# A change to a kernel

A Trainium2 kernel in raw Bass. Each change is traced through the code before it is run; then its result is given, and at the end why.

## The inputs

From the reference program:

~~~python
kernel_name = 'mk_cond_seq_d4_seqx_r4_3f8c28'
~~~

The reference program's inputs, by name, type and shape:

~~~text
x: float32 [64, 64, 256]
cond_1024: float32 [64, 256]
mask_BxS_bk1: bool [64, 64]
L0_cond_norm1_w: float32 [256]
L0_cond_film1_w: float32 [256, 512]
L0_cond_film1_b: float32 [512]
L0_cond_q_w: float32 [256, 256]
L0_cond_q_b: float32 [256]
L0_cond_k_w: float32 [256, 256]
L0_cond_k_b: float32 [256]
L0_cond_v_w: float32 [256, 256]
L0_cond_v_b: float32 [256]
L0_cond_proj_w: float32 [256, 256]
L0_cond_proj_b: float32 [256]
L0_cond_norm2_w: float32 [256]
L0_cond_film2_w: float32 [256, 512]
L0_cond_film2_b: float32 [512]
L0_cond_mlp_w1: float32 [256, 1024]
L0_cond_mlp_b1: float32 [1024]
L0_cond_mlp_w2: float32 [1024, 256]
L0_cond_mlp_b2: float32 [256]
L1_cond_g1: float32 [256]
L1_cond_g2: float32 [256]
L1_cond_w_qkv: float32 [256, 768]
L1_cond_b_qkv: float32 [768]
L1_cond_w_ao: float32 [256, 256]
L1_cond_b_ao: float32 [256]
L1_cond_w_fc: float32 [256, 2048]
L1_cond_b_fc: float32 [2048]
L1_cond_w_fo: float32 [1024, 256]
L1_cond_b_fo: float32 [256]
L1_cond_w_t1: float32 [256, 512]
L1_cond_b_t1: float32 [512]
L1_cond_w_t2: float32 [256, 1024]
L1_cond_b_t2: float32 [1024]
L2_cond_W_mod: float32 [256, 1536]
L2_cond_b_mod: float32 [1536]
L2_cond_W_qkv: float32 [256, 3072]
L2_cond_W_out: float32 [1024, 256]
L2_cond_b_out: float32 [256]
L2_cond_W1: float32 [256, 1024]
L2_cond_b1: float32 [1024]
L2_cond_W2: float32 [1024, 256]
L2_cond_b2: float32 [256]
L3_cond_qkv_w: float32 [768, 256]
L3_cond_qkv_b: float32 [768]
L3_cond_proj_w: float32 [256, 256]
L3_cond_proj_b: float32 [256]
L3_cond_fc1_w: float32 [1024, 256]
L3_cond_fc1_b: float32 [1024]
L3_cond_fc2_w: float32 [256, 1024]
L3_cond_fc2_b: float32 [256]
L3_cond_ada_w: float32 [1536, 256]
L3_cond_ada_b: float32 [1536]
~~~

## The kernel

This version passes the check below. Parts that the changes do not touch are left out, as marked.

~~~python
from contextlib import ExitStack
import numpy as np
import concourse.bass as bass
from concourse import mybir
ALU = mybir.AluOpType
ACT = mybir.ActivationFunctionType
AX = mybir.AxisListType
F32 = mybir.dt.float32
F32R = mybir.dt.float32r
U8 = mybir.dt.uint8
P = 128
S = 64
D = 256
DC = D // P
BLK = 512
SEQ = BLK // S
TILES = BLK // P
PAIRS = 8
HID = 8
HW = 17
MASKED = 4e9
CREDIT = 2
PHASES = [(kind, layer) for layer in range(4) for kind in ("attn", "mlp")]
UP = {("attn", 0): DC * 768, ("mlp", 0): DC * 1024, ("attn", 1): DC * 1280, ("mlp", 1): DC * 2048,
      ("attn", 2): DC * 3072, ("mlp", 2): DC * 1024, ("attn", 3): DC * 768, ("mlp", 3): DC * 1024}
DOWN = {(kind, layer): (8 if kind == "mlp" or layer == 2 else 2) * D for kind, layer in PHASES}
EPS = (1e-6, float(np.finfo(np.float32).eps), 1e-5, 1e-6)
SCORE_SCALE = (1 / 16, 1 / 4, 1 / 8, 1 / 4)
MOD = {("attn", 0): (0, 2, None), ("mlp", 0): (4, 6, None), ("attn", 1): (10, 8, None), ("mlp", 1): (14, 12, None),
       ("attn", 2): (18, 16, 20), ("mlp", 2): (24, 22, 26), ("attn", 3): (30, 28, 32), ("mlp", 3): (36, 34, 38)}
MODS = 40
MOD_COLS = {"film": DC * 1024, "t1": DC * 512, "mod2": DC * 1536, "mod3": DC * 1536, "t2": DC * 1024}
VEC = {}
# ... lines 34 to 40 left out
VECS = sum(n for _, n in VEC.values())
def order_of(kind, layer):
    prev = lambda s, k=0: (s, k, -1)
    own = lambda s, k=0: (s, k, 0)
    nxt = lambda s, k=0: (s, k, 1)
# ... lines 46 to 48 left out
                own("up", 6), own("down", 4), nxt("split"), own("up", 7), own("down", 5), own("down", 6),
                nxt("up", 0), own("down", 7), nxt("up", 1)]
    if layer == 0:
        return [own("scores"), nxt("stats"), own("v", 0), own("even_out"), nxt("norm"), own("v", 1), prev("proj"),
                nxt("turn"), own("probs_t"), nxt("split"), prev("back"), nxt("q", 0), own("pv"),
                own("share"), nxt("q", 1), nxt("k", 0), nxt("k", 1)]
    if layer in (1, 3):
        return [own("scores", 0), prev("probs_t", 7), own("q", 1), own("q_out", 1), prev("pv", 6), own("share"), own("scores", 1), own("probs_t", 0), own("v", 0), prev("pv", 7), own("v_out", 0), own("v", 1), own("v_out", 1), nxt("stats"), own("scores", 2), own("probs_t", 1), prev("merge"), own("k", 1), own("k_out", 1), own("pv", 0), nxt("norm"), own("scores", 3), own("probs_t", 2), prev("proj"), own("pv", 1), nxt("turn"), own("scores", 4), own("probs_t", 3), prev("back"), own("pv", 2), nxt("split"), own("scores", 5), own("probs_t", 4), own("pv", 3), nxt("k", 0), nxt("k_out", 0), own("scores", 6), own("probs_t", 5), own("pv", 4), nxt("q", 0), nxt("q_out", 0), own("scores", 7), own("probs_t", 6), own("pv", 5)]
    body = [prev("even_out", 7), own("scores", 0), own("q", 1), prev("pv", 6), own("k", 1), prev("pv2", 6),
            prev("probs_t", 7), own("v", 0), prev("proj", 5), prev("pv", 7), own("v", 1), prev("pv2", 7),
            own("even_out", 0), own("scores", 1), own("v", 2), own("v", 3), prev("proj", 6), own("probs_t", 0),
            own("q", 2), own("share"), own("k", 2), own("v", 4), prev("proj", 7), own("v", 5), own("v", 6),
            prev("back"), own("v", 7)]
    for p in range(2, PAIRS):
        body += [own("even_out", p - 1), own("scores", p)]
        if p < 7:
            body += [own("q", p + 1), own("pv", p - 2), own("k", p + 1), own("pv2", p - 2), own("probs_t", p - 1)]
        else:
            body += [own("pv", 5), nxt("q", 0), own("pv2", 5), nxt("k", 0), own("probs_t", 6)]
        body += {3: [nxt("stats")], 4: [nxt("norm")], 6: [nxt("turn"), nxt("split")]}.get(p, [])
        body += [own("proj", p - 3)] if p >= 3 else []
    return body
TABLE_AFTER = [("v", 0), ("v", 1), ("proj", 0), ("back", 0), ("pv", 0), ("share", 0)]
TABLE_BANKS = (3, 5)
W0_PARTS = 4
def fills_of(kind, layer):
    body = order_of(kind, layer)
    fills = [("turn", 0), ("turn", 1)]
    for off in (1, 0, -1):
        for s, k, o in body:
            if o == off and s in ("q", "k", "v"):
                fills += [(s, k)] * (2 if layer == 1 and s != "v" else 1)
    return fills
def counts_of(kind, layer):
    c = dict(stats_raw=1, stats=1, mean_sq=1 if layer < 2 else 0, rstd_in=1, rstd=1, normed=1, eps_added=1, modded=2,
             h_hi=2, h=2, out_rows=2, x_done=1)
    if kind == "mlp":
        n = HID * (2 if layer == 1 else 1)
        c.update({"a_full0": 1, "a_full1": 1, "a_free0": 1, "a_free1": 1,
                  "s_full0": n // 2, "s_full1": n // 2, "s_free0": n // 2, "s_free1": n // 2,
                  "hid32": HID, "hid_hi": HID, "hid": HID, "down": HID, "gate_in": HID if layer == 1 else 0,
                  "back": 1})
        return c
    fills = {0: 8, 1: 12, 2: 26, 3: 8}[layer] // 2
    c.update({"a_full0": fills, "a_full1": fills, "a_free0": fills, "a_free1": fills})
    n = 1 if layer == 0 else PAIRS
    c.update({"s_full0": n - n // 2, "s_full1": n // 2, "s_free0": n - n // 2, "s_free1": n // 2,
              "row_max": n, "shifted": n * (2 if layer == 0 else 1), "probs": n, "t_full": n, "probs_t": n})
    if layer in (0, 2):
        c.update(row_sum=n, row_inv=n, even=n)
    if layer == 0:
        c.update(q=2, k=2, v=2, w_full=3, w_free=1, att_hi=2, att=2)
    if layer in (1, 3):
        c.update(o_full=n, o_inv=n // 2, o_free=n // 2, q=2 * 2, k=4 * 2, v=2 * 2, q32=2, w_full=3, w_free=1, att_hi=2, att=2)
    if layer == 1:
        c.update(rot_a=4, rot_b=4, k32=2)
    if layer == 3:
        c.update(masked=n)
    if layer == 2:
        c.update(q=n, k=n, v=8, pv1=n, o_full=n, o_free=n, att_hi=n, att=n, proj=n, w_full=1)
    return c
NAMES = sorted({name for ph in PHASES for name in counts_of(*ph)})
def build(nc, x_in, cond_in, mask_k_in, mask_q_in, vec_in, modw_in, weights_in, out, phases=len(PHASES)):
    batch = cond_in.shape[2]
    blocks = batch // SEQ
    tiles = blocks * TILES
    before = {name: [0] for name in NAMES}
    for ph in range(len(PHASES)):
        for name in NAMES:
            before[name].append(before[name][-1] + blocks * counts_of(*PHASES[ph]).get(name, 0))
    def n_at(name, ph, b, k):
        return b * counts_of(*PHASES[ph]).get(name, 0) + (CREDIT + before[name][ph] + k)
    with ExitStack() as ctx:
        sem = {name: ctx.enter_context(nc.semaphore(name)) for name in NAMES}
        x_loaded = ctx.enter_context(nc.semaphore("x_loaded"))
        vec_loaded = ctx.enter_context(nc.semaphore("vec_loaded"))
        modw_loaded = {name: ctx.enter_context(nc.semaphore(f"modw_{name}_loaded")) for name in MOD_COLS}
        w0_staged = ctx.enter_context(nc.semaphore("w0_staged"))
        w0_hi_done = ctx.enter_context(nc.semaphore("w0_hi_done"))
        w0_ready = ctx.enter_context(nc.semaphore("w0_ready"))
        t1_ready = ctx.enter_context(nc.semaphore("t1_ready"))
        mask_loaded = ctx.enter_context(nc.semaphore("mask_loaded"))
        w_staged = ctx.enter_context(nc.semaphore("w_staged"))
        w_hi_done = ctx.enter_context(nc.semaphore("w_hi_done"))
        w_ready = ctx.enter_context(nc.semaphore("w_ready"))
        consts_ready = ctx.enter_context(nc.semaphore("consts_ready"))
        prepared = ctx.enter_context(nc.semaphore("prepared"))
        mask_made = ctx.enter_context(nc.semaphore("mask_made"))
        mod_mm = ctx.enter_context(nc.semaphore("mod_mm"))
        mod_act = ctx.enter_context(nc.semaphore("mod_act"))
        mod_dve = ctx.enter_context(nc.semaphore("mod_dve"))
        waits_passed = ctx.enter_context(nc.semaphore("waits_passed"))
        stored = ctx.enter_context(nc.semaphore("stored"))
        at = [nc.sbuf_base + (-nc.sbuf_base) % 32]
        def place(name, shape, dt, where=None):
            size = int(np.prod(shape[1:])) * (1 if dt == U8 else 4)
            size += -size % 32
            offset = at[0] if where is None else where
            if where is None:
                at[0] += size
            assert offset + size <= nc.sbuf_usable_end, (name, offset, size)
            return nc.alloc_sbuf_tensor_at(name, shape, dt, offset=offset)
        xres = place("xres", [P, tiles, D], F32)
# ... lines 152 to 154 left out
        hm = place("hm", [P, DC, BLK], F32)
        h_hi = place("h_hi", [P, DC, BLK], F32R)
        h_lo = place("h_lo", [P, DC, BLK], F32R)
# ... lines 158 to 166 left out
        sm = place("sm", [P, 2, SEQ], F32)
        ri = place("ri", [P, 2, SEQ], F32)
        mask_q8 = place("mask_q8", [P, batch], U8)
        work = at[0]
        pb = place("pb", [P, 2, BLK], F32)
        pt = place("pt", [P, 2, BLK], F32)
        at_hi = place("at_hi", [P, 2, BLK], F32R)
# ... lines 174 to 184 left out
        w_hi, w_lo = [], []
        for ph, (kind, layer) in enumerate(PHASES):
# ... lines 187 to 206 left out
        w0_staged_sb = place("w0_staged_sb", [P, UP["attn", 0] + DOWN["attn", 0]], F32, free)
# ... lines 208 to 211 left out
        psum = ctx.enter_context(nc.psum_tensor("psum", [P, 8, 512], F32))
        A_BANK, S_BANK, T_BANK, O_BANK, W_BANK = 0, 2, 4, 5, 6
        acc_a = [psum[:, A_BANK + i, :] for i in range(2)]
        scores = [psum[:, S_BANK + i, :] for i in range(2)]
# ... lines 216 to 219 left out
        def col(name, k=0, n=1):
            o = VEC[name][0] + k
            return vec[:, o:o + n]
        ident = col("ident", 0, P)
        def by_seq(ap):
            return ap.rearrange("p (b k) -> p b k", k=S)
        def over_tokens(per_seq):
            return per_seq.unsqueeze(2).to_broadcast([per_seq.shape[0], per_seq.shape[1], S])
        def modulation(slot, c, b):
            return over_tokens(mod[:, slot + c, bass.ds(b * SEQ, SEQ)])
        def run_phases(stage_of, engine, before_loop=None):
            orders = [order_of(*key) for key in PHASES[:phases]]
            def stages(ph, offset):
                return [(s, k) for s, k, off in orders[ph] if off == offset]
# ... lines 234 to 262 left out
        def shares_before(ph):
            return sum((UP[PHASES[q]] + DOWN[PHASES[q]]) // part_of(q, blocks) for q in range(1, ph))
        def pool_helps(ph):
            return PHASES[ph] in (("attn", 1), ("attn", 3))
        def is_first(b):
            return isinstance(b, int) and b == 0
        def a_slot(ph, s, k):
            return fills_of(*PHASES[ph]).index((s, k))
        def rotation(ph, s, k):
            fills = [f for f in fills_of(*PHASES[ph])[2::2] if f[0] in ("q", "k")]
            return fills.index((s, k)) + 1
        def wait_alone(eng, semaphore, value):
            eng.wait_ge(semaphore, value)
            eng.sem_inc(waits_passed, 1)
        def last_h_reader(ph, b):
            kind, layer = PHASES[ph - 1 if ph and is_first(b) else ph]
            name = "a_full1" if kind == "attn" else "s_full0" if layer == 1 else "s_full1"
            return sem[name], n_at(name, ph, b, 0)
        block = ctx.enter_context(nc.Block())
        @block.sync
        def _(sp):
# ... lines 284 to 287 left out
            for name, cols in MOD_COLS.items():
                modw_src[name] = modw_in[:, o:o + cols]
                o += cols
            sp.dma_start(cond[:, :, :], cond_in).then_inc(vec_loaded, 16)
            sp.dma_start(vec[:, :], vec_in).then_inc(vec_loaded, 16)
            sp.dma_start(modw["film"][:, :], modw_src["film"]).then_inc(modw_loaded["film"], 16)
            sp.dma_start(xres[:, 0:TILES, :], x_src[:, 0:TILES, :]).then_inc(x_loaded, 16)
            sp.dma_start(w0_staged_sb[:, :], weights_in[0]).then_inc(w0_staged, 16)
            sp.dma_start(xres[:, TILES:tiles, :], x_src[:, TILES:tiles, :]).then_inc(x_loaded, 16)
            if phases > 1:
                sp.dma_start(stage[:, 0:part_of(1, blocks)], weights_in[1][:, 0:part_of(1, blocks)]).then_inc(w_staged, 16)
            for name in ("t1", "mod2", "t2", "mod3"):
                sp.dma_start(modw[name][:, :], modw_src[name]).then_inc(modw_loaded[name], 16)
            sp.dma_start(mask_q8[:, :], mask_q_in).then_inc(mask_loaded, 16)
            for ph in range(1, phases):
                cols = (UP[PHASES[ph]] + DOWN[PHASES[ph]]) // blocks
                parts = -(-cols // 1024)
                part = cols // parts
                if ph == 6:
                    sp.wait_ge(sem["x_done"], n_at("x_done", 5, 0, 1))
                    sp.dma_start(mask_k8[:, :], mask_k_in.partition_broadcast(P)).then_inc(mask_loaded, 16)
                for i in range(blocks * parts):
                    n = shares_before(ph) + i
                    if n == 0:
                        continue
                    sp.wait_ge(w_ready, n)
                    sp.dma_start(stage[:, 0:part], weights_in[ph][:, i * part:(i + 1) * part]).then_inc(w_staged, 16)
            last = phases - 1
            with sp.Fori(0, blocks) as b:
                sp.wait_ge(sem["x_done"], n_at("x_done", last, b, 1 + 1))
# ... lines 318 to 321 left out
        def _(pe):
            def mod_product(name, rhs, bank, first, n_out):
                for m in range(n_out):
                    dst = psum[:, bank, m * batch:(m + 1) * batch]
                    for kc in range(DC):
                        w = kc * (MOD_COLS[name] // DC) + (first + m) * P
                        ins = nc.tensor.matmul(dst, modw[name][:, w:w + P], rhs[:, kc, :], start=kc == 0, stop=kc == DC - 1)
                ins.then_inc(mod_mm, 1)
# ... lines 330 to 332 left out
            def table_part(n):
                if n == 0:
                    pe.wait_ge(modw_loaded["t1"], 16)
                    mod_product("t1", cond, TABLE_BANKS[0], 0, 4)
                elif n == 1:
                    pe.wait_ge(mod_act, 1)
                    pe.wait_ge(modw_loaded["mod2"], 16)
                    mod_product("mod2", cond_silu, TABLE_BANKS[1], 0, 8)
                elif n == 2:
                    pe.wait_ge(t1_ready, 2)
                    pe.wait_ge(modw_loaded["t2"], 16)
                    mod_product("t2", t1_h, TABLE_BANKS[0], 0, 8)
                elif n == 3:
                    pe.wait_ge(mod_dve, 2)
                    mod_product("mod2", cond_silu, TABLE_BANKS[1], 8, 4)
                elif n == 4:
                    pe.wait_ge(mod_dve, 3)
                    pe.wait_ge(modw_loaded["mod3"], 16)
                    mod_product("mod3", cond_silu, TABLE_BANKS[0], 0, 8)
                else:
                    pe.wait_ge(mod_dve, 4)
                    mod_product("mod3", cond_silu, TABLE_BANKS[1], 8, 4)
            def weight(ph, part, kc, o, n=P):
                key = PHASES[ph]
                if part == "up":
                    c = kc * (UP[key] // DC) + o
                else:
                    c = UP[key] + kc * D + o
                return w_hi[ph][:, c:c + n], w_lo[ph][:, c:c + n]
            def project(dst, pairs, start=True, stop=True):
                for j, ((s_hi, s_lo), (m_hi, m_lo)) in enumerate(pairs):
                    nc.tensor.matmul(dst, s_lo, m_hi, start=start and j == 0, stop=False)
                    nc.tensor.matmul(dst, s_hi, m_lo, start=False, stop=False)
                    ins = nc.tensor.matmul(dst, s_hi, m_hi, start=False, stop=stop and j == len(pairs) - 1)
                return ins
            def fill_a(ph, b, n):
                pe.wait_ge(sem[f"a_free{n % 2}"], n_at(f"a_free{n % 2}", ph, b, n // 2))
                return acc_a[n % 2]
            def up_rows(ph, b, n, o):
                ins = project(fill_a(ph, b, n), [(weight(ph, "up", kc, o), (h_hi[:, kc, :], h_lo[:, kc, :]))
                                                 for kc in range(DC)])
                ins.then_inc(sem[f"a_full{n % 2}"], 1)
            def stage_of(ph, s, k, b):
# ... lines 376 to 387 left out
                    pe.wait_ge(sem["x_done"], n_at("x_done", ph, 0, 1))
# ... lines 389 to 445 left out
                                                   kx[:, c, 2 * j + g, :, :], start=True, stop=True)
                    ins.then_inc(sem[f"s_full{slot}"], 1)
                elif s == "probs_t":
                    ready = "even" if layer in (0, 2) else "probs"
                    pe.wait_ge(sem[ready], n_at(ready, ph, b, k + 1))
                    pe.wait_ge(sem["probs_t"], n_at("probs_t", ph, b, k))
                    for t in range(TILES):
                        ins = nc.tensor.transpose(probs_tp[:, t * P:(t + 1) * P], pb[:, slot, t * P:(t + 1) * P], ident)
                    ins.then_inc(sem["t_full"], 1)
                elif s == "pv" and layer == 0:
                    pe.wait_ge(sem["probs_t"], n_at("probs_t", ph, b, 1))
                    pe.wait_ge(sem["v"], n_at("v", ph, b, 2))
                    pe.wait_ge(sem["x_done"], n_at("x_done", ph, b, 1))
                    for m in range(DC):
                        for t in range(TILES):
# ... lines 461 to 463 left out
                elif s == "pv" and layer in (1, 3):
                    pe.wait_ge(sem["probs_t"], n_at("probs_t", ph, b, k + 1))
                    pe.wait_ge(sem["v"], n_at("v", ph, b, 4))
                    if slot == 0:
# ... lines 468 to 479 left out
                        pe.wait_ge(sem["probs_t"], n_at("probs_t", ph, b, k + 1))
# ... lines 481 to 495 left out
                    pe.wait_ge(sem["x_done"], n_at("x_done", ph, b, 1))
# ... lines 497 to 502 left out
                        pe.wait_ge(sem["x_done"], n_at("x_done", ph, b, 1))
# ... lines 504 to 506 left out
                    ins.then_inc(sem["proj"], 1)
# ... lines 508 to 536 left out
                        pe.wait_ge(sem["x_done"], n_at("x_done", ph, b, 1))
# ... lines 538 to 542 left out
                    ins.then_inc(sem["back" if kind == "mlp" else "w_full"], 1)
            pe.wait_ge(sem["x_done"], n_at("x_done", 0, 0, 1))
# ... lines 545 to 552 left out
            def table_part(n):
                if n == 0:
                    nc.scalar.activation(cond_silu[:, :, :], cond[:, :, :], ACT.Silu).then_inc(mod_act, 1)
                    act.wait_ge(mod_mm, 2)
                    for kc in range(DC):
                        nc.scalar.activation(t1_g[:, kc, :], psum[:, TABLE_BANKS[0], (2 + kc) * batch:(3 + kc) * batch],
                                             ACT.Silu, bias=col("t1_b", 2 + kc)).then_inc(mod_act, 1)
# ... lines 560 to 570 left out
                        nc.scalar.activation(h_hi[:, m, :], hm[:, m, :], ACT.Copy).then_inc(sem["h_hi"], 1)
# ... lines 572 to 641 left out
                                ins.then_inc(sem["probs"], 1)
# ... lines 643 to 645 left out
                                             scale=SCORE_SCALE[layer]).then_inc(sem["probs"], 1)
# ... lines 647 to 652 left out
                    nc.scalar.activation(pt[:, slot, :], probs_tp, ACT.Copy).then_inc(sem["probs_t"], 1)
# ... lines 654 to 665 left out
                    act.wait_ge(sem["proj"], n_at("proj", ph, b, k - 1))
# ... lines 667 to 691 left out
                    act.wait_ge(sem["back"], n_at("back", ph, b, 0))
# ... lines 693 to 697 left out
        def _(dve):
            dve.wait_ge(vec_loaded, 32)
            def mod_bias(slots, first, n):
                nc.vector.tensor_tensor(mod[:, first:first + n, :],
                                        slots.rearrange("p (n b) -> p n b", b=batch)[:, 0:n, :],
                                        col("mod_b", first, n).unsqueeze(2).to_broadcast([P, n, batch]),
                                        ALU.add).then_inc(mod_dve, 1)
            def mod_scale(slot, norm):
                for c in range(DC):
                    ap = mod[:, slot + c, :]
                    if norm is None:
                        nc.vector.tensor_scalar(ap, ap, 1.0, None, ALU.add).then_inc(consts_ready, 1)
                    else:
                        nc.vector.tensor_scalar(ap, ap, 1.0, col("norm", norm + c), ALU.add, ALU.mult).then_inc(consts_ready, 1)
            for layer in range(4):
                nc.vector.memset(eps_t[:, layer, :], EPS[layer]).then_inc(consts_ready, 1)
            nc.vector.memset(half_t[:, :], -0.5).then_inc(consts_ready, 1)
            nc.vector.memset(pb[:, :, :], 0.0).then_inc(consts_ready, 1)
            full = 8 * batch
            dve.wait_ge(mod_mm, 1)
            mod_bias(psum[:, 0, 0:full], 0, 8)
            dve.wait_ge(mod_dve, 1)
            for ph, norm in ((0, 0), (1, 2)):
                mod_scale(MOD[PHASES[ph]][0], norm)
            dve.wait_ge(consts_ready, 6 + 4)
            dve.sem_inc(sem["x_done"], 1)
            part = w0_staged_sb.shape[1] // W0_PARTS
            for n in range(W0_PARTS):
                where = slice(n * part, (n + 1) * part)
                dve.wait_ge(w0_hi_done, n + 1)
                nc.vector.tensor_tensor(w_lo[0][:, where], w0_staged_sb[:, where], w_hi[0][:, where].bitcast(F32),
                                        ALU.subtract).then_inc(w0_ready, 1)
            def table_part(n):
                first, second = (psum[:, bank, 0:full] for bank in TABLE_BANKS)
                if n == 0:
                    dve.wait_ge(mod_act, 3)
                    for kc in range(DC):
                        nc.vector.scalar_tensor_tensor(t1_h[:, kc, :], first[:, kc * batch:(kc + 1) * batch], col("t1_b", kc),
                                                       t1_g[:, kc, :], ALU.add, ALU.mult).then_inc(t1_ready, 1)
                    return
                dve.wait_ge(mod_mm, n + 2)
                if n == 1:
                    mod_bias(second, 16, 8)
                elif n == 2:
                    mod_bias(first, 8, 8)
                elif n == 3:
                    mod_bias(second, 24, 4)
                elif n == 4:
                    mod_bias(first, 28, 8)
                else:
                    mod_bias(second, 36, 4)
                    dve.wait_ge(mod_dve, 6)
                    for ph, norm in ((2, 4), (3, 6), (4, None), (5, None), (6, None), (7, None)):
                        mod_scale(MOD[PHASES[ph]][0], norm)
                    dve.wait_ge(consts_ready, 10 + 12)
            def stage_of(ph, s, k, b):
                kind, layer = PHASES[ph]
                c, j, slot = k // 4, k % 4, k % 2
                scale, shift, gate = MOD[PHASES[ph]]
                if s == "table":
                    table_part(k)
                if s == "share" and PHASES[ph] == ("mlp", 2) and isinstance(b, int) and b == blocks - 1:
                    dve.wait_ge(mask_loaded, 32)
                    nc.vector.tensor_tensor(by_seq(mask_bad[:, :]), over_tokens(mask_q8[:, :]), by_seq(mask_k8[:, :]),
                                            ALU.is_gt).then_inc(mask_made, 1)
                    dve.wait_ge(mask_made, 1)
                elif s == "stats":
                    if ph == 0 and isinstance(b, int):
                        dve.wait_ge(x_loaded, 16 * min(b + 1, 2))
                    if ph and isinstance(b, int) and b < 2:
                        dve.wait_ge(sem["x_done"], n_at("x_done", ph - 1, b + 1, 1))
                    for t in range(TILES):
                        ins = nc.vector.bn_stats(st[:, t, :], xres[:, b * TILES + t, :])
                    ins.then_inc(sem["stats_raw"], 1)
                    wait_alone(dve, sem["stats_raw"], n_at("stats_raw", ph, b, 1))
                    for t in range(TILES):
                        ins = nc.vector.bn_aggr(mv[:, t, :], st[:, t, :])
                    ins.then_inc(sem["stats"], 1)
                    dve.wait_ge(sem["stats"], n_at("stats", ph, b, 1))
                    if layer < 2:
                        nc.vector.tensor_tensor(ms[:, :], mv[:, :, 0], mv[:, :, 0], ALU.mult).then_inc(sem["mean_sq"], 1)
                        dve.wait_ge(sem["mean_sq"], n_at("mean_sq", ph, b, 1))
                        nc.vector.tensor_tensor(ms[:, :], ms[:, :], mv[:, :, 1], ALU.add).then_inc(sem["rstd_in"], 1)
# ... lines 781 to 791 left out
                elif s == "turn":
                    dve.wait_ge(sem["h"], n_at("h", ph, b, 0))
                    for m in range(DC):
                        n = n_at(f"a_full{m}", ph, b, 1)
                        dve.wait_ge(sem[f"a_full{m}"], n)
                        nc.vector.tensor_tensor(by_seq(hm[:, m, :]), by_seq(acc_a[m]), modulation(scale, m, b),
                                                ALU.mult).then_inc(sem[f"a_free{m}"], 1)
                    for m in range(DC if not pool_helps(ph) else 0):
                        dve.wait_ge(sem[f"a_free{m}"], n_at(f"a_free{m}", ph, b, 1))
                        nc.vector.tensor_tensor(by_seq(hm[:, m, :]), by_seq(hm[:, m, :]), modulation(shift, m, b),
                                                ALU.add).then_inc(sem["modded"], 1)
                elif s == "split" and not pool_helps(ph):
                    for m in range(DC):
                        dve.wait_ge(sem["h_hi"], n_at("h_hi", ph, b, m + 1))
                        nc.vector.tensor_tensor(h_lo[:, m, :], hm[:, m, :], h_hi[:, m, :].bitcast(F32),
                                                ALU.subtract).then_inc(sem["h"], 1)
                elif s in ("q", "k") and layer == 1:
                    n = a_slot(ph, s, k)
# ... lines 810 to 815 left out
                    for u, (bias, tab, cnt) in enumerate(((f"{s}1", "cos", "rot_a"), (f"{s}s1", "sin", "rot_b"))):
                        dve.wait_ge(sem[f"a_full{u}"], n_at(f"a_full{u}", ph, b, n // 2 + 1))
                        nc.vector.scalar_tensor_tensor(by_seq(rot[:, which, u, :]), by_seq(acc_a[u]), col(bias, k),
                                                       col(tab, 0, S).unsqueeze(1).to_broadcast([P, SEQ, S]),
                                                       ALU.add, ALU.mult).then_inc(sem[cnt], 1)
                        dve.wait_ge(sem[cnt], n_at(cnt, ph, b, nth))
                        dve.sem_inc(sem[f"a_free{u}"], 1)
# ... lines 823 to 843 left out
                elif s == "scores":
# ... lines 845 to 848 left out
                    if layer == 3:
                        nc.vector.scalar_tensor_tensor(pb[:, slot, :].rearrange("p (r w) -> p r w", w=P),
                                                       mask_bad[:, bass.ds(b * BLK + j * P, P)].unsqueeze(1).to_broadcast([P, 4, P]),
                                                       -MASKED, scores[slot].rearrange("p (r w) -> p r w", w=P),
                                                       ALU.mult, ALU.add).then_inc(sem["masked"], 1)
                        dve.wait_ge(sem["masked"], n_at("masked", ph, b, k + 1))
                        dve.sem_inc(sem[f"s_free{slot}"], 1)
                        sc = dst
                    nc.vector.tensor_reduce(mx[:, slot, :], sc, AX.X, ALU.max).then_inc(sem["row_max"], 1)
                    dve.wait_ge(sem["row_max"], n_at("row_max", ph, b, k + 1))
                    nc.vector.tensor_tensor(dst, sc, over_tokens(mx[:, slot, :]), ALU.subtract).then_inc(sem["shifted"], 1)
                    if layer != 3:
                        dve.wait_ge(sem["shifted"], n_at("shifted", ph, b, k + 1))
                        dve.sem_inc(sem[f"s_free{slot}"], 1)
                elif s == "even_out":
                    dve.wait_ge(sem["probs"], n_at("probs", ph, b, k + 1))
                    if layer == 0:
                        src, n = pb[:, 0, :].rearrange("p (t k) -> p t k", k=P), TILES
                    else:
                        src, n = by_seq(pb[:, slot, :]), SEQ
                    nc.vector.tensor_reduce(sm[:, slot, 0:n], src, AX.X, ALU.add).then_inc(sem["row_sum"], 1)
                    dve.wait_ge(sem["row_sum"], n_at("row_sum", ph, b, k + 1))
                    dve.wait_ge(sem["even"], n_at("even", ph, b, k - 1))
                    nc.vector.reciprocal(ri[:, slot, 0:n], sm[:, slot, 0:n]).then_inc(sem["row_inv"], 1)
                elif s == "pv" and layer in (1, 3):
                    if slot == 0:
# ... lines 875 to 877 left out
                    inv = ri[:, :, :].rearrange("p a (b r) -> p (a b) r", r=4)
                    nc.vector.reciprocal(inv, o4[:, :, :, HW - 1]).then_inc(sem["o_inv"], 1)
                    dve.wait_ge(sem["o_inv"], n_at("o_inv", ph, b, k // 2 + 1))
                    if k == 1:
                        dve.wait_ge(sem["w_full"], n_at("w_full", ph, b, -2))
                    u = (k // 2) % 2
                    nc.vector.tensor_tensor(on[:, 4 * u:4 * u + 4, c * S:(c + 1) * S].rearrange("p g (r w) -> p g r w", r=4),
                                            o4[:, :, :, 0:HW - 1], inv.unsqueeze(3).to_broadcast([P, 4, 4, 16]),
                                            ALU.mult).then_inc(sem["o_free"], 1)
                elif (s == "pv" and layer == 0) or s == "merge":
                    for m in range(DC):
# ... lines 889 to 919 left out
                        dve.wait_ge(sem["back"], n_at("back", ph, b, 0))
# ... lines 921 to 923 left out
                        dve.wait_ge(sem["proj"], n_at("proj", ph, b, PAIRS))
# ... lines 925 to 930 left out
                        dve.wait_ge(sem["back"], n_at("back", ph, b, 1))
# ... lines 932 to 937 left out
                    nc.vector.tensor_tensor(xs, xs, src, ALU.add).then_inc(sem["x_done"], 1)
            run_phases(stage_of, dve, lambda ph: dve.wait_ge(sem["x_done"], n_at("x_done", ph, 0, 1)))
        @block.gpsimd
        def _(pool):
# ... lines 942 to 957 left out
            def prepare_attention():
                nc.gpsimd.memset(kx[:, :, :, :, :], 0.0).then_inc(prepared, 1)
                nc.gpsimd.memset(vb[:, :, :, :], 0.0).then_inc(prepared, 1)
                prepares[0] += 2
                pool.wait_ge(prepared, prepares[0])
                for g in range(2):
                    rows = slice(g * S, (g + 1) * S)
                    nc.gpsimd.memset(vb[rows, :, g, :].rearrange("p t (r w) -> p t r w", w=HW)[:, :, :, HW - 1],
                                     1.0).then_inc(prepared, 1)
                    prepares[0] += 1
                    pool.wait_ge(prepared, prepares[0])
            prepares = [0]
            def stage_of(ph, s, k, b):
                kind, layer = PHASES[ph]
                slot = k % 2
                if s == "stats":
                    pool.wait_ge(sem["rstd_in"], n_at("rstd_in", ph, b, 1))
                    nc.gpsimd.tensor_tensor(ms[:, :], ms[:, :], eps_t[:, layer, :], ALU.add).then_inc(sem["eps_added"], 1)
                    pool.wait_ge(sem["eps_added"], n_at("eps_added", ph, b, 1))
                    nc.gpsimd.tensor_tensor(rstd[:, :], ms[:, :], half_t[:, :], ALU.pow).then_inc(sem["rstd"], 1)
                elif s == "turn" and pool_helps(ph):
                    for m in range(DC):
                        pool.wait_ge(sem[f"a_free{m}"], n_at(f"a_free{m}", ph, b, 1))
                        nc.gpsimd.tensor_tensor(by_seq(hm[:, m, :]), by_seq(hm[:, m, :]), modulation(MOD[PHASES[ph]][1], m, b),
                                                ALU.add).then_inc(sem["modded"], 1)
                elif s == "split" and pool_helps(ph):
                    for m in range(DC):
                        pool.wait_ge(sem["h_hi"], n_at("h_hi", ph, b, m + 1))
                        nc.gpsimd.tensor_tensor(h_lo[:, m, :], hm[:, m, :], h_hi[:, m, :].bitcast(F32),
                                                ALU.subtract).then_inc(sem["h"], 1)
                elif s in ("q", "k") and layer == 1:
                    pool.wait_ge(sem["rot_b"], n_at("rot_b", ph, b, rotation(ph, s, k)))
                    if s == "q":
                        nc.gpsimd.tensor_tensor(rot[:, 0, 0, :], rot[:, 0, 0, :], rot[:, 0, 1, :], ALU.add).then_inc(sem["q32"], 1)
                    else:
                        nc.gpsimd.tensor_tensor(rot[:, 1, 0, :], rot[:, 1, 0, :], rot[:, 1, 1, :], ALU.add).then_inc(sem["k32"], 1)
                elif s == "even_out":
                    pool.wait_ge(sem["row_inv"], n_at("row_inv", ph, b, k + 1))
                    if layer == 0:
                        ap = pb[:, 0, :].rearrange("p (t k) -> p t k", k=P)
                        inv = ri[:, 0, 0:TILES].unsqueeze(2).to_broadcast([P, TILES, P])
                    else:
                        ap, inv = by_seq(pb[:, slot, :]), over_tokens(ri[:, slot, :])
                    nc.gpsimd.tensor_tensor(ap, ap, inv, ALU.mult).then_inc(sem["even"], 1)
                elif s == "share":
                    if is_first(b):
                        pool.wait_ge(sem["x_done"], n_at("x_done", ph, 0, 1))
                        if PHASES[ph + 1:ph + 2] in ([("attn", 1)], [("attn", 3)]):
                            prepare_attention()
                    split_next(ph, b)
            run_phases(stage_of, pool)
def part_of(ph, blocks):
    cols = (UP[PHASES[ph]] + DOWN[PHASES[ph]]) // blocks
    return cols // -(-cols // 1024)
def rows_first(w):
    return w.reshape(-1, P, w.shape[1]).transpose(1, 0, 2)
# ... lines 1014 to 1020 left out
    def weights(up, down):
        return np.concatenate([rows_first(up).reshape(P, -1), rows_first(down).reshape(P, -1)], axis=1)
# ... lines 1023 to 1036 left out
    def cols(v):
        return v.reshape(-1, P).T
# ... lines 1039 to 1068 left out
def kernel(**inputs):
# ... lines 1070 to 1074 left out
    for name, a in arrays.items():
        sent[f"in_{name}_dram"] = a
        dram[name] = nc.dram_tensor(f"in_{name}_dram", a.shape, mybir.dt.from_np(a.dtype), kind="ExternalInput").ap()
    out = nc.dram_tensor("out_0_dram", (batch * S // P, P, D), F32, kind="ExternalOutput").ap()
# ... lines 1079 to 1082 left out
PHASE_LIMIT = len(PHASES)
~~~

## The check

Each version is built for the chip and then run in the instruction-level simulator with its race detector on. The run must end, and the outputs must be finite and agree with the reference within bounds. A version can fail by a data race, a semaphore race, a deadlock, NaN or inf, wrong values, a read of memory that it has not written, or a refusal by the build. The simulator fills memory that was never written with NaN and refuses most reads of bytes that still belong to an earlier tile. The race detector takes semaphore waits and drains, with what follows from them, as order. Queue order serves between TensorE's matmuls and transposes, except in the row-tile case below; on another engine it does not order a compute instruction's write after an earlier compute instruction's read, whatever the distance. It also counts as data races, when nothing orders them, two engines on one PSUM bank and 32-partition quadrant, reads included; two matmuls from different row tiles of one tiling mode into one bank and quadrant; and two Pool instructions in which different Q7 cores both read or both write the same 16 partitions, the cores being counted from each operand's start partition. A wait on an engine's compute instruction covers its earlier compute instructions. Most reads of SBUF or PSUM bytes last written under another tensor's name are refused, padding included.

## Change 1, to the kernel above

~~~diff
--- before.py
+++ after.py
@@ -49,9 +49,9 @@
                 own("up", 6), own("down", 4), nxt("split"), own("up", 7), own("down", 5), own("down", 6),
                 nxt("up", 0), own("down", 7), nxt("up", 1)]
     if layer == 0:
-        return [own("scores"), nxt("stats"), own("v", 0), own("even_out"), nxt("norm"), own("v", 1), prev("proj"),
-                nxt("turn"), own("probs_t"), nxt("split"), prev("back"), nxt("q", 0), own("pv"),
-                own("share"), nxt("q", 1), nxt("k", 0), nxt("k", 1)]
+        return [prev("probs_t"), nxt("stats"), own("scores"), prev("pv"), nxt("norm"), own("v", 0), nxt("turn"),
+                own("v", 1), nxt("split"), prev("proj"), nxt("q", 0), nxt("q", 1), prev("back"), nxt("k", 0),
+                nxt("k", 1), own("even_out"), own("share")]
     if layer in (1, 3):
         return [own("scores", 0), prev("probs_t", 7), own("q", 1), own("q_out", 1), prev("pv", 6), own("share"), own("scores", 1), own("probs_t", 0), own("v", 0), prev("pv", 7), own("v_out", 0), own("v", 1), own("v_out", 1), nxt("stats"), own("scores", 2), own("probs_t", 1), prev("merge"), own("k", 1), own("k_out", 1), own("pv", 0), nxt("norm"), own("scores", 3), own("probs_t", 2), prev("proj"), own("pv", 1), nxt("turn"), own("scores", 4), own("probs_t", 3), prev("back"), own("pv", 2), nxt("split"), own("scores", 5), own("probs_t", 4), own("pv", 3), nxt("k", 0), nxt("k_out", 0), own("scores", 6), own("probs_t", 5), own("pv", 4), nxt("q", 0), nxt("q_out", 0), own("scores", 7), own("probs_t", 6), own("pv", 5)]
     body = [prev("even_out", 7), own("scores", 0), own("q", 1), prev("pv", 6), own("k", 1), prev("pv2", 6),
@@ -62,13 +62,14 @@
     for p in range(2, PAIRS):
         body += [own("even_out", p - 1), own("scores", p)]
         if p < 7:
-            body += [own("q", p + 1), own("pv", p - 2), own("k", p + 1), own("pv2", p - 2), own("probs_t", p - 1)]
+            body += [own("q", p + 1), own("pv", p - 2), own("k", p + 1)] + ([nxt("turn")] if p == 6 else [])
+            body += [own("pv2", p - 2), own("probs_t", p - 1)]
         else:
             body += [own("pv", 5), nxt("q", 0), own("pv2", 5), nxt("k", 0), own("probs_t", 6)]
-        body += {3: [nxt("stats")], 4: [nxt("norm")], 6: [nxt("turn"), nxt("split")]}.get(p, [])
+        body += {3: [nxt("stats")], 4: [nxt("norm")], 6: [nxt("split")]}.get(p, [])
         body += [own("proj", p - 3)] if p >= 3 else []
     return body
-TABLE_AFTER = [("v", 0), ("v", 1), ("proj", 0), ("back", 0), ("pv", 0), ("share", 0)]
+TABLE_AFTER = [("pv", 0), ("v", 0), ("v", 1), ("proj", 0), ("back", 0), ("share", 0)]
 TABLE_BANKS = (3, 5)
 W0_PARTS = 4
 def fills_of(kind, layer):
@@ -120,7 +121,8 @@
         return b * counts_of(*PHASES[ph]).get(name, 0) + (CREDIT + before[name][ph] + k)
     with ExitStack() as ctx:
         sem = {name: ctx.enter_context(nc.semaphore(name)) for name in NAMES}
-        x_loaded = ctx.enter_context(nc.semaphore("x_loaded"))
+        x_first_loaded = ctx.enter_context(nc.semaphore("x_first_loaded"))
+        x_rest_loaded = ctx.enter_context(nc.semaphore("x_rest_loaded"))
         vec_loaded = ctx.enter_context(nc.semaphore("vec_loaded"))
         modw_loaded = {name: ctx.enter_context(nc.semaphore(f"modw_{name}_loaded")) for name in MOD_COLS}
         w0_staged = ctx.enter_context(nc.semaphore("w0_staged"))
@@ -290,10 +292,10 @@
                 o += cols
             sp.dma_start(cond[:, :, :], cond_in).then_inc(vec_loaded, 16)
             sp.dma_start(vec[:, :], vec_in).then_inc(vec_loaded, 16)
+            sp.dma_start(xres[:, 0:TILES, :], x_src[:, 0:TILES, :]).then_inc(x_first_loaded, 16)
             sp.dma_start(modw["film"][:, :], modw_src["film"]).then_inc(modw_loaded["film"], 16)
-            sp.dma_start(xres[:, 0:TILES, :], x_src[:, 0:TILES, :]).then_inc(x_loaded, 16)
             sp.dma_start(w0_staged_sb[:, :], weights_in[0]).then_inc(w0_staged, 16)
-            sp.dma_start(xres[:, TILES:tiles, :], x_src[:, TILES:tiles, :]).then_inc(x_loaded, 16)
+            sp.dma_start(xres[:, TILES:tiles, :], x_src[:, TILES:tiles, :]).then_inc(x_rest_loaded, 16)
             if phases > 1:
                 sp.dma_start(stage[:, 0:part_of(1, blocks)], weights_in[1][:, 0:part_of(1, blocks)]).then_inc(w_staged, 16)
             for name in ("t1", "mod2", "t2", "mod3"):
@@ -714,19 +716,22 @@
             nc.vector.memset(half_t[:, :], -0.5).then_inc(consts_ready, 1)
             nc.vector.memset(pb[:, :, :], 0.0).then_inc(consts_ready, 1)
             full = 8 * batch
-            dve.wait_ge(mod_mm, 1)
-            mod_bias(psum[:, 0, 0:full], 0, 8)
-            dve.wait_ge(mod_dve, 1)
-            for ph, norm in ((0, 0), (1, 2)):
-                mod_scale(MOD[PHASES[ph]][0], norm)
-            dve.wait_ge(consts_ready, 6 + 4)
-            dve.sem_inc(sem["x_done"], 1)
-            part = w0_staged_sb.shape[1] // W0_PARTS
-            for n in range(W0_PARTS):
-                where = slice(n * part, (n + 1) * part)
-                dve.wait_ge(w0_hi_done, n + 1)
-                nc.vector.tensor_tensor(w_lo[0][:, where], w0_staged_sb[:, where], w_hi[0][:, where].bitcast(F32),
-                                        ALU.subtract).then_inc(w0_ready, 1)
+            dve.wait_ge(consts_ready, 6)
+            def layer0_table():
+                dve.wait_ge(mod_mm, 1)
+                mod_bias(psum[:, 0, 0:full], 0, 8)
+                dve.wait_ge(mod_dve, 1)
+                for ph, norm in ((0, 0), (1, 2)):
+                    mod_scale(MOD[PHASES[ph]][0], norm)
+                dve.wait_ge(consts_ready, 6 + 4)
+                dve.sem_inc(sem["x_done"], 1)
+            def first_weights_lo():
+                part = w0_staged_sb.shape[1] // W0_PARTS
+                for n in range(W0_PARTS):
+                    where = slice(n * part, (n + 1) * part)
+                    dve.wait_ge(w0_hi_done, n + 1)
+                    nc.vector.tensor_tensor(w_lo[0][:, where], w0_staged_sb[:, where], w_hi[0][:, where].bitcast(F32),
+                                            ALU.subtract).then_inc(w0_ready, 1)
             def table_part(n):
                 first, second = (psum[:, bank, 0:full] for bank in TABLE_BANKS)
                 if n == 0:
@@ -756,6 +761,10 @@
                 scale, shift, gate = MOD[PHASES[ph]]
                 if s == "table":
                     table_part(k)
+                if ph == 0 and is_first(b) and s == "turn":
+                    layer0_table()
+                if ph == 0 and is_first(b) and s == "split":
+                    first_weights_lo()
                 if s == "share" and PHASES[ph] == ("mlp", 2) and isinstance(b, int) and b == blocks - 1:
                     dve.wait_ge(mask_loaded, 32)
                     nc.vector.tensor_tensor(by_seq(mask_bad[:, :]), over_tokens(mask_q8[:, :]), by_seq(mask_k8[:, :]),
@@ -763,7 +772,7 @@
                     dve.wait_ge(mask_made, 1)
                 elif s == "stats":
                     if ph == 0 and isinstance(b, int):
-                        dve.wait_ge(x_loaded, 16 * min(b + 1, 2))
+                        dve.wait_ge(x_first_loaded if b == 0 else x_rest_loaded, 16)
                     if ph and isinstance(b, int) and b < 2:
                         dve.wait_ge(sem["x_done"], n_at("x_done", ph - 1, b + 1, 1))
                     for t in range(TILES):
~~~

### Trace

1. Inventory of the diff, in order.
- `order_of`, layer 0 attention: new stage list. `probs_t` and `pv` become `prev` stages, `nxt("turn")` now precedes `own("v", 1)`, and `even_out` and `share` come last. It touches the A banks 0 and 1, `a_full*`, `a_free*`, `hm`, `h_hi`, `pb` and `pt`.
- `order_of`, layer 2: `nxt("turn")` at p = 6 moves ahead of `pv2` and `probs_t`.
- `TABLE_AFTER`: `("pv", 0)` becomes first. Banks 3 and 5, `mod_mm`, `mod_act`, `mod_dve`.
- `x_loaded` splits into `x_first_loaded` and `x_rest_loaded`; the first x load moves ahead of the film load.
- DVE prologue: `dve.wait_ge(consts_ready, 6)` is added; the film table and low weight parts become functions called at `turn` and `split` of phase 0, block 0.
- `stats` waits on one of the two new semaphores.

2. Layer 0 list against the A-bank slot numbering. `fills_of` starts with `[("turn", 0), ("turn", 1)]`, then takes `q`, `k`, `v` by offset 1, 0, -1. Under the new list offset 1 gives q0, q1, k0, k1 and offset 0 gives v0, v1. Slots of a block are turn0 = 0, turn1 = 1, q0 = 2, q1 = 3, k0 = 4, k1 = 5, v0 = 6, v1 = 7. Bank is n % 2, so bank 1 takes turn1, q1, k1, v1. `counts_of` gives 8 // 2 = 4 per bank per block, which agrees. The numbering is unchanged from the old list.

3. Does execution follow that numbering? With blocks run as a pipeline, iteration b runs `own` for block b and `nxt` for block b+1. The old list had `own("v", 0)`, `own("v", 1)`, then `nxt("turn")`: slots 6, 7 of b, then 0, 1 of b+1. The new list has `own("v", 0), nxt("turn"), own("v", 1)`: slot 6 of b, slots 0 and 1 of b+1, then slot 7 of b. On bank 1 the order is now turn1(b+1) before v1(b).

4. Numbers for phase 0, b = 0. `n_at` gives b * 4 + 2 + k for `a_free1` and `a_full1`, with 2 as the starting credit. Block 0's turn1, q1 and k1 have each been filled and freed, so both counters stand at 5.
- PE reaches `turn` of block 1. A fill of slot 1 through `fill_a` waits `n_at("a_free1", 0, 1, 0)` = 4 + 2 + 0 = 6. The sixth count is the freeing of v1 of block 0.
- v1 of block 0 is the next A stage on PE, after `turn`. PE cannot reach it while waiting, so it is never filled and never freed.
The counter stays at 5 while PE needs 6.

5. Question: does PE's `turn` use that wait? PE's `turn` body is left out, so its wait is not visible. The DVE side is printed: `n = n_at(f"a_full{m}", ph, b, 1)` then `dve.wait_ge(sem[f"a_full{m}"], n)`. For block 1 and m = 1 this is 4 + 2 + 1 = 7. Without v1 of block 0, PE's turn1 brings `a_full1` only to 6. DVE therefore waits for a fill that PE issues after its `turn`. If `turn` took no `a_free1` wait, v1's `fill_a` asks for 2 + 3 = 5, which is met, and v1 would overwrite the unread transpose. The per-block counts leave no reading in which the new order works. `acc_a` has only two banks and each fill is counted in `a_free`, so the protected form stops.

6. Could `run_phases` restore the order? Its body is partly left out. `stages(ph, offset)` returns stages in list order, and nothing printed sorts by slot. Separate instruction streams do not help, because `turn` and `v` both run on PE, and MATMULs start and complete in program order as the Trainium skill's TensorE page states. A later product cannot pass a blocked transpose.

7. Middle and last trips. For block b the need is 4(b+1) + 2 = 4b + 6 against 4b + 5 available, so every trip with a next block has the same gap of one. The last block has no `nxt` in this phase, but the first trip already blocks. At least two blocks exist, since `xres[:, TILES:tiles, :]` is loaded separately.

8. Corroboration from `last_h_reader`. For attention it names `a_full1` at `n_at(name, ph, b, 0)`: the new h may be written once all of bank 1's fills of the previous block are made. That count assumes v1(b) precedes any bank 1 fill of b+1, as the old list had.

9. Layer 2 hunk. At p = 6 the body runs q 7, pv 4, k 7, then `nxt("turn")`; `own("v", 7)` came in the first part, and `nxt("q", 0)` at p = 7. All own A fills precede the turn, so the counts there hold.

10. `TABLE_AFTER`. In the new list the order is pv, v0, v1, proj, back, share, matching parts 0 to 5 in one iteration that has both `prev` and `own`. The insertion lines are left out. Phase 0 counts one `scores`, in slot 0 (bank 2), and no `o_full`; the full use of banks 3 and 5 there is not printed.

11. `x_loaded` split. Each new semaphore has one DMA of 16, and `stats` for b = 0 waits the first, for integer b above 0 the second. Two in-flight DMAs no longer share one count, in line with the Trainium skill's DMA page.

12. DVE prologue. Six memsets give `consts_ready` 6, and `dve.wait_ge(consts_ready, 6)` precedes `stats`, so Pool's use of `eps_t` and `half_t` after `rstd_in` is ordered. At `turn`, `layer0_table()` increments `x_done` before the `a_full` wait, so PE's initial `n_at("x_done", 0, 0, 1)` = 3 is released in time. Bank 0 is read by `mod_bias` before that increment. The low weights come at `split`, before q. No cycle appears in the printed part, though Pool's and ACT's opening lines are left out.

13. Weighing. The swapped pair `nxt("turn")` and `own("v", 1)` breaks the bank 1 count on the first trip on every schedule. PE should wait for `a_free1` = 6 with 5 present, while DVE waits for `a_full1` = 7. An overwrite would come first only if the unseen PE `turn` lacked its bank wait. The forecast is a deadlock in phase 0.

Verdict before the run: it deadlocks (chance of passing: 8 in 100).

### Result

The version deadlocked.

~~~text
DeadlockException: Deadlock detected!
simulate(): machine quiescent with 20 timeline(s) still parked — deadlock:
  core 0 I-13291: parked on SemWait { wait: SyncWait { sync_type: semaphore, id: 134, ant_name: Some("row_inv"), wait_mode: sem_ge_imm, wait_value: Some(3), wait_reg: None }, receive_overhead_ns: 35 }
  core 0 I-182: parked on SemWait { wait: SyncWait { sync_type: semaphore, id: 166, ant_name: Some("w_ready"), wait_mode: sem_ge_imm, wait_value: Some(1), wait_reg: None }, receive_overhead_ns: 0 }
  core 0 I-423: parked on SemWait { wait: SyncWait { sync_type: semaphore, id: 101, ant_name: Some("a_free1"), wait_mode: sem_ge_imm, wait_value: Some(6), wait_reg: None }, receive_overhead_ns: 29 }
  core 0 I-7154: parked on SemWait { wait: SyncWait { sync_type: semaphore, id: 103, ant_name: Some("a_full1"), wait_mode: sem_ge_imm, wait_value: Some(6), wait_reg: None }, receive_overhead_ns: 4 }
  core 0 I-9900: parked on SemWait { wait: SyncWait { sync_type: semaphore, id: 103, ant_name: Some("a_full1"), wait_mode: sem_ge_imm, wait_value: Some(7), wait_reg: None }, receive_overhead_ns: 7 }
[cut]
~~~

## Trying a fix

Steps 3 to 5 found it: `a_free1` parked at 6 is PE's slot 1 fill, `a_full1` at 7 is DVE's `turn`, both for block 1. `a_full1` at 6 matches `last_h_reader`, step 8. The cut message hides the rest. `own("v", 1)` must precede `nxt("turn")`.

~~~diff
--- before.py
+++ after.py
@@ -50,6 +50,6 @@
                 nxt("up", 0), own("down", 7), nxt("up", 1)]
     if layer == 0:
-        return [prev("probs_t"), nxt("stats"), own("scores"), prev("pv"), nxt("norm"), own("v", 0), nxt("turn"),
-                own("v", 1), nxt("split"), prev("proj"), nxt("q", 0), nxt("q", 1), prev("back"), nxt("k", 0),
+        return [prev("probs_t"), nxt("stats"), own("scores"), prev("pv"), nxt("norm"), own("v", 0), own("v", 1),
+                nxt("turn"), nxt("split"), prev("proj"), nxt("q", 0), nxt("q", 1), prev("back"), nxt("k", 0),
                 nxt("k", 1), own("even_out"), own("share")]
     if layer in (1, 3):
~~~

With `own("v", 1)` first, bank 1 is filled and freed a fourth time, so `a_free1` and `a_full1` reach 6 before the next `turn`, which then gives DVE its 7. `fills_of` and the counts stay the same. The remaining risk is what the deadlock hid: the joins between phases in the left-out part of `run_phases`, the moved table parts, and reuse of `pb` and `pt` with `probs_t` and `pv` one iteration later. The printed waits order those buffers. Chance of passing: 77 in 100.

The patched version passed the check.

The run confirms that slot order cures the deadlock, on no chip yet. The patch gives up only the placing of the stage at `nxt("turn")` ahead of `own("v", 1)`, in this phase; no run tested the other hunks alone. "The printed waits order those buffers" says too much: the DVE wait before `scores` writes `pb` and ACT's before it writes `pt` are left out. `a_full1` at 6 fits v1's reader as well as `last_h_reader`. That `a_free1` at 6 is PE's `turn` rests on a left-out body.

## Why change 1 failed

The rule comes from the code: waits counted by slot on two alternating banks need the issue order on each bank to equal the slot order of `fills_of`, across neighbouring blocks too. Before the change `own("v", 0), own("v", 1)` stood ahead of `nxt("turn")`, which kept it. The waits cannot be met on a chip either (not run); the Trainium skill's page on hangs lists unsatisfiable semaphore waits as a cause.

The trace in hindsight. The forecast of a deadlock in phase 0 was right. Steps 3 to 5 decided it, and they hold. Steps 3 and 6 rested on the partly left-out `run_phases`, and steps 4 and 5 on PE's unprinted `turn` body. The message shows a wait for `a_free1` at 6 that was never met, so the overwrite of step 5 did not come first. Steps 10 and 12 left the table insertion and the opening lines of Pool and ACT open. The patched version passed with both as they were, which shows no fault there, though the lines remain unprinted.

To carry over. When a stage list is reordered and its waits are computed from a fixed slot number, check for each bank that the issue order across neighbouring blocks still equals the slot order, by counting the increments available at the first wait that spans two blocks.
